# A change to a kernel

A Trainium2 kernel in Tile. Each change is traced through the code before it is run; then its result is given, and at the end why.

## The inputs

The reference program's inputs, by name, type and shape:

~~~text
L0_attn_x: float32 [4, 512, 128]
L0_attn_w_qkv: float32 [384, 128]
L0_attn_b_qkv: float32 [384]
L0_attn_w_out: float32 [128, 128]
L0_attn_b_out: float32 [128]
L0_ffn_Wg: float32 [128, 8]
L0_ffn_W1: float32 [8, 128, 256]
L0_ffn_b1: float32 [8, 256]
L0_ffn_W2: float32 [8, 256, 128]
L0_ffn_b2: float32 [8, 128]
L0_c: float32 [4, 128]
L0_wmod: float32 [128, 768]
L1_attn_Wq: float32 [128, 128]
L1_attn_Wk: float32 [128, 128]
L1_attn_Wv: float32 [128, 128]
L1_attn_Wo: float32 [128, 128]
L1_attn_bo: float32 [128]
L1_attn_betas: float32 [1, 4, 1, 1]
L1_attn_mem: float32 [4, 32, 32]
L1_attn_z: float32 [4, 32, 1]
L1_ffn_Wqkv: float32 [6, 128, 3072]
L1_ffn_q_scale: float32 [6, 64]
L1_ffn_k_scale: float32 [6, 64]
L1_ffn_Wo: float32 [6, 1024, 128]
L1_ffn_ln_g: float32 [6, 128]
L1_ffn_ln_b: float32 [6, 128]
L1_ffn_W1: float32 [6, 128, 682]
L1_ffn_b1: float32 [6, 682]
L1_ffn_W2: float32 [6, 341, 128]
L1_ffn_b2: float32 [6, 128]
L1_c: float32 [4, 128]
L1_wmod: float32 [128, 768]
~~~

## The kernel

This version passes the check below. Parts that the changes do not touch are left out, as marked.

~~~python
from contextlib import ExitStack
import numpy as np
import concourse.bass as bass
import concourse.tile as tile
from concourse import mybir
from concourse._compat import with_exitstack
F32 = mybir.dt.float32
BF16 = mybir.dt.bfloat16
AF = mybir.ActivationFunctionType
ALU = mybir.AluOpType
AX = mybir.AxisListType
PSUM = bass.MemoryType.PSUM
B, S, D = 4, 512, 128
P = 128
NT = B * S
TB = S // P
H0, HD0 = 16, 8
KA = HD0 + 2
E, FH = 8, 256
# ... lines 20 to 31 stand in the diff
def adaln_kernel(ctx: ExitStack, tc: tile.TileContext, a: dict):
    nc = tc.nc
    mm = nc.tensor.matmul
    tr = nc.tensor.transpose
    act = nc.scalar.activation
    vec, pool_e = nc.vector, nc.gpsimd
    const = ctx.enter_context(tc.tile_pool(name="const", bufs=1))
    state = ctx.enter_context(tc.tile_pool(name="state", bufs=1))
    ln = ctx.enter_context(tc.tile_pool(name="ln", bufs=2))
    def load(src, shape, name, pool=const, q=None, **kw):
        t = pool.tile(list(shape), F32, name=name, **kw)
        (q or nc.sync).dma_start(t, src)
        return t
    xT = [load(a["xT"][:, b * S : (b + 1) * S], [P, S], f"xT{b}", state) for b in range(B)]
    zT = [state.tile([P, S], F32, name=f"zT{b}") for b in range(B)]
    ident = load(a["ident"], [P, P], "ident")
# ... lines 48 to 57 stand in the diff
    pool_e.memset(ones_w, 1.0)
    mhalf = const.tile([P, 2 * HW], F32, name="mhalf")
    pool_e.memset(mhalf, -0.5)
    wls = [ctx.enter_context(tc.tile_pool(name="wl0", bufs=1))]
    early = ctx.enter_context(ExitStack())
    w0 = early.enter_context(tc.tile_pool(name="w0", bufs=1))
    wa = early.enter_context(tc.tile_pool(name="wa", bufs=1))
    conds = [
        (load(a[f"c{n}T"], [P, B], f"cT{n}", wa), load(a[f"wmod{n}"], [P, 6 * D], f"wmod{n}", wa))
        for n in range(2)
    ]
    wqk = load(a["wqk0"], [P, 2, 4, P], "wqk0", w0)
    wv = load(a["wv0"], [P, D], "wv0", w0)
    bv = w0.tile([P, D], F32, name="bv0")
    nc.sync.dma_start(bv, a["bv0"].broadcast_to([P, D]))
    wo0 = load(a["wo0"], [P, D], "wo0", w0)
    bo0 = load(a["bo0"], [P, 1], "bo0", w0)
    wg = load(a["wg"], [P, E], "wg", wa)
    ew1 = load(a["ew1"], [P, E, FH], "ew1", wa)
    ew2 = load(a["ew2"], [P, E, 2, D], "ew2", wa, nc.scalar)
    eb1 = load(a["eb1"], [P, E, 2], "eb1", wa)
    eb2 = load(a["eb2"], [E, D], "eb2", wa)
    sel = load(a["sel"], [E, E, P], "sel", wa)
    low = wa.tile([P, E, E], F32, name="low")
    nc.sync.dma_start(low, a["low"].broadcast_to([P, E, E]))
    wqkv1 = load(a["wqkv1"], [P, 3, D], "wqkv1", wa)
    wo1 = load(a["wo1"], [P, D], "wo1", wa)
    bo1 = load(a["bo1"], [P, 1], "bo1", wa)
    gb = wa.tile([P, H1], F32, name="gb1")
    nc.sync.dma_start(gb, a["betas"].broadcast_to([P, H1]))
    mz = wa.tile([P, D + H1], F32, name="mz")
    pool_e.memset(mz, 0.0)
    for h in range(H1):
        r = slice(h * HD1, (h + 1) * HD1)
        nc.sync.dma_start(mz[r, h * HD1 : (h + 1) * HD1], a["mem"][h])
        nc.sync.dma_start(mz[r, D + h : D + h + 1], a["z"][h])
# ... lines 94 to 114 stand in the diff
        xc = ln.tile([P, S], F32, name="ln_xc")
        vec.tensor_tensor(xc, src, pm, ALU.subtract)
        sq = ln.tile([P, S], F32, name="ln_sq")
        act(sq, xc, AF.Square)
        yield
        pv = ps.tile([P, S], F32, name="ln_ps", tag="small")
        for t in range(TB):
            mm(pv[:, t : t + 1], sq[:, t * P : (t + 1) * P], mean_w[:, 0:1], start=True, stop=True)
        rs = ln.tile([P, TB], F32, name="ln_rs")
        vec.tensor_scalar(rs, pv[:, 0:TB], EPS, None, ALU.add)
        rp = ln.tile([P, TB], F32, name="ln_rp")
        pool_e.tensor_tensor(rp, rs, mhalf[:, 0:TB], ALU.pow)
        dg = ln.tile([P, TB, P], F32, name="ln_dg")
        vec.tensor_tensor(
            dg,
            ident.unsqueeze(1).broadcast_to([P, TB, P]),
            rp.unsqueeze(2).broadcast_to([P, TB, P]),
            ALU.mult,
        )
        yield
        pb = ps.tile([P, S], F32, name="ln_ps", tag="small")
        mm(pb, ones_w, dg.rearrange("p t q -> p (t q)"), start=True, stop=True)
        xn = ln.tile([P, S], F32, name="ln_xn")
        vec.tensor_tensor(xn, xc, pb, ALU.mult)
        pool_e.tensor_scalar(out, xn, scale, bias, ALU.mult, ALU.add)
        yield
    def run(pieces):
        for _ in pieces:
            pass
    def modulation(layer, ps):
        cT, wm = conds[layer]
        e = const.tile([P, B], F32, name=f"mod_e{layer}")
        act(e, cT, AF.Exp, scale=-1.0)
        vec.tensor_scalar(e, e, 1.0, None, ALU.add)
        vec.reciprocal(e, e)
        sl = const.tile([P, B], F32, name=f"mod_s{layer}")
        vec.tensor_tensor(sl, cT, e, ALU.mult)
        pm = ps.tile([P, S], F32, name="mod_ps", tag="small")
        for i in range(6):
            mm(pm[:, i * B : (i + 1) * B], wm[:, i * D : (i + 1) * D], sl, start=True, stop=True)
        mod = const.tile([P, 6, B], F32, name=f"mod{layer}")
        vec.tensor_copy(mod.rearrange("p s b -> p (s b)"), pm[:, 0 : 6 * B])
        for i in (1, 4):
            vec.tensor_scalar(mod[:, i, :], mod[:, i, :], 1.0, None, ALU.add)
        for i in (2, 5):
            g = mod[:, i, :]
            sg = const.tile([P, B], F32, name=f"mod_sg{layer}{i}")
            vec.tensor_scalar(sg, g, 0.0, 2.0, ALU.is_ge, ALU.mult)
            vec.tensor_scalar(sg, sg, -1.0, None, ALU.add)
            ab = const.tile([P, B], F32, name=f"mod_ab{layer}{i}")
            vec.scalar_tensor_tensor(ab, g, -1.0, g, ALU.mult, ALU.max)
            vec.tensor_scalar(ab, ab, 0.25, None, ALU.max)
            vec.tensor_tensor(g, sg, ab, ALU.mult)
        return mod
    def col(mod, i, b):
        return mod[:, i, b : b + 1]
    def pipeline(units, stages):
        last = max(lag for _, lag in stages)
        for i in range(len(units) + last):
            for f, lag in stages:
                if 0 <= i - lag < len(units):
                    f(units[i - lag])
    with ExitStack() as ph:
        io = ph.enter_context(tc.tile_pool(name="io0", bufs=2))
        work = ph.enter_context(tc.tile_pool(name="work0", bufs=2))
        ps = ph.enter_context(tc.tile_pool(name="ps0", bufs=1, space=PSUM))
        ps_s = ph.enter_context(tc.tile_pool(name="ps0s", bufs=3, space=PSUM))
        ps_o = ph.enter_context(tc.tile_pool(name="ps0o", bufs=1, space=PSUM))
        ph.enter_context(tc.manual_schedule(engines={mybir.EngineType.PE}))
        mod0 = modulation(0, ps)
        sb = load(a["sb0"], [P, 2, 5], "sb0", w0)
        hTs, proj, peak, sums, pend = {}, {}, {}, {}, []
# ... lines 187 to 189 left out
        def project(b):
            hT = hTs.pop(b)
            qk = io.tile([P, 2, 4, S], F32, name="qk0")
            for j in range(4):
                pp = ps_s.tile([P, 2, S], F32, name="s0", tag="s")
                for w in range(2):
                    mm(pp[:, w, :], wqk[:, w, j, :], hT, start=True, stop=True)
                vec.tensor_scalar(
                    qk[:, 0, j, :], pp[:, 0, :], sb[:, 0, 1 + j : 2 + j], sb[:, 0, 0:1], ALU.add, ALU.mult
                )
                act(qk[:, 1, j, :], pp[:, 1, :], AF.Identity, bias=sb[:, 1, 1 + j : 2 + j])
            for g in range(4):
                r = 32 * g + HD0
                for w, row in ((0, r + 1), (1, r)):
                    nc.sync.dma_start(qk[row : row + 1, w, :, :], a["pos0"][w : w + 1])
            pv = ps.tile([P, S], F32, name="pv0", tag="small")
            for t in range(TB):
                mm(pv[:, t * P : (t + 1) * P], hT[:, t * P : (t + 1) * P], wv, start=True, stop=True)
            v = io.tile([P, TB, H0 + 3, HD0 + 1], F32, name="v0")
            pool_e.memset(v[:, :, H0:, :], 0.0)
            pool_e.memset(v[:, :, 0:H0, HD0 : HD0 + 1], 1.0)
            for t in range(TB):
                vec.tensor_tensor(
                    v[:, t, 0:H0, 0:HD0],
                    pv[:, t * P : (t + 1) * P].rearrange("p (h d) -> p h d", h=H0),
                    bv.rearrange("p (h d) -> p h d", h=H0),
                    ALU.add,
                )
            proj[b] = qk, v.rearrange("p t h d -> p t (h d)")
        def scores(n, masks, left, right):
            ss = [ps_s.tile([P, 2, S], F32, name="s0", tag="s") for _ in range(2)]
# ... lines 221 to 229 left out
        def maxima(unit, qb):
            b, j = unit
            qk = proj[b][0]
            if qb == 0:
                peak[unit] = work.tile([P, 4, TB], F32, name="nm0", bufs=3)
            kl = (qb + 1) * P
            ss = scores(
# ... lines 237 to 243 left out
        def shift(unit):
            b, j = unit
            pt = ps.tile([P, S], F32, name="nt0", tag="small")
# ... lines 247 to 255 left out
        def weights(unit, kb):
            b, j = unit
            qk = proj[b][0]
            k0 = kb * P
            ss = scores(
# ... lines 261 to 265 left out
            pp = []
# ... lines 267 to 271 left out
        def values():
            unit, kb, pp = pend.pop(0)
            b, j = unit
            if kb == 0:
                sums[unit] = ps_o.tile([P, S], F32, name="o0")
            o, k0 = sums[unit], kb * P
            for u in range(2):
                for x in range(2):
                    g = 2 * u + x
                    h0 = (4 * g + j) * (HD0 + 1)
                    mm(
# ... lines 283 to 287 left out
                        skip_group_check=True,
# ... lines 289 to 295 left out
        def merge(b):
            os_ = [sums.pop((b, j)) for j in range(4)]
            oT = work.tile([P, S], F32, name="oT0", bufs=1)
            for t in range(TB):
                ts = slice(t * P, (t + 1) * P)
                pt = ps.tile([P, 4, P], F32, name="ot0", tag="small")
# ... lines 302 to 313 left out
            py = ps.tile([P, S], F32, name="py0", tag="small")
# ... lines 315 to 319 left out
        later = []
        def piece():
            while later:
                try:
                    next(later[0])
                    return
                except StopIteration:
                    later.pop(0)
# ... lines 328 to 330 left out
        units = [(b, j) for b in range(B) for j in range(4)]
# ... lines 332 to 358 left out
    with ExitStack() as ph:
        io = ph.enter_context(tc.tile_pool(name="io0f", bufs=2))
        work = ph.enter_context(tc.tile_pool(name="work0f", bufs=3))
        ps = ph.enter_context(tc.tile_pool(name="ps0f", bufs=2, space=PSUM))
        ps_h = ph.enter_context(tc.tile_pool(name="ps0h", bufs=2, space=PSUM))
        ps_b = ph.enter_context(tc.tile_pool(name="ps0b", bufs=2, space=PSUM))
        ps_o = ph.enter_context(tc.tile_pool(name="ps0fo", bufs=2, space=PSUM))
        for b in range(B):
# ... lines 367 to 400 left out
            po = ps_o.tile([P, S], F32, name="po")
            mm(po, eb2, sT, start=True, stop=False)
            for e in range(E):
                pb = ps_b.tile([P, S], F32, name="pb")
                mm(pb, sel[:, e, :], sT, start=True, stop=True)
                for c in range(2):
# ... lines 407 to 410 left out
                    hs = work.tile([P, S], F32, name="hs")
# ... lines 412 to 414 left out
    with ExitStack() as ph:
        io = ph.enter_context(tc.tile_pool(name="io1", bufs=3))
        work = ph.enter_context(tc.tile_pool(name="work1", bufs=2))
        ps = ph.enter_context(tc.tile_pool(name="ps1", bufs=1, space=PSUM))
        ps_s = ph.enter_context(tc.tile_pool(name="ps1s", bufs=2, space=PSUM))
        ps_o = ph.enter_context(tc.tile_pool(name="ps1o", bufs=3, space=PSUM))
        ph.enter_context(tc.manual_schedule(engines={mybir.EngineType.PE}))
        mod1 = modulation(1, ps)
        g1 = wa.tile([P, H1], F32, name="g1")
        act(g1, gb, AF.Exp, scale=-1.0)
# ... lines 425 to 428 left out
        hTs, proj, peak, shifts, sums, pend = {}, {}, {}, {}, {}, []
        HV = HD1 + 1
# ... lines 431 to 433 left out
        def project(b):
            hT = hTs.pop(b)
            qk = io.tile([P, 2, S], F32, name="qk1")
            pp = ps_s.tile([P, 2, S], F32, name="s1", tag="s")
            for w in range(2):
                mm(pp[:, w, :], wqkv1[:, w, :], hT, start=True, stop=True)
            nc.scalar.copy(qk, pp)
            sq = io.tile([P, S], F32, name="sq1")
            vec.tensor_scalar(sq, qk[:, 0, :], 0.0, None, ALU.min)
            act(sq, sq, AF.Exp)
            vec.scalar_tensor_tensor(sq, qk[:, 0, :], 0.0, sq, ALU.max, ALU.add)
            pv = ps.tile([P, S], F32, name="pv1", tag="small")
            for t in range(TB):
                ts = slice(t * P, (t + 1) * P)
                mm(pv[:, ts], hT[:, ts], wqkv1[:, 2, :], start=True, stop=True)
            v = io.tile([P, TB, H1 + 1, HV], F32, name="v1")
            pool_e.memset(v[:, :, H1, :], 0.0)
            pool_e.memset(v[:, :, 0:H1, HD1:], 1.0)
            vec.tensor_copy(v[:, :, 0:H1, 0:HD1], pv.rearrange("p (t h d) -> p t h d", t=TB, h=H1))
            proj[b] = qk, v.rearrange("p t h d -> p t (h d)"), sq
        rows = [slice(32 * g, 32 * g + 32) for g in range(4)]
        def scores(n, masks, left, right, last):
            ss = [ps_s.tile([P, 2, S], F32, name="s1", tag="s") for _ in range(2)]
# ... lines 457 to 464 left out
        def maxima(b, qb):
            qk = proj[b][0]
# ... lines 467 to 469 left out
            ss = scores(
# ... lines 471 to 478 left out
        def shift(b):
            pt = ps.tile([P, S], F32, name="nt1", tag="small")
# ... lines 481 to 489 left out
        def weights(b, kb):
            qk = proj[b][0]
            k0 = kb * P
            n = S - k0
            ss = scores(
# ... lines 495 to 504 left out
            pp = []
# ... lines 506 to 510 left out
        def values():
            b, kb, pp = pend.pop(0)
            if kb == 0:
                sums[b] = [ps_o.tile([P, S], F32, name="o1") for _ in range(2)]
            k0 = kb * P
            for u in range(2):
                for x in range(2):
                    h0 = (2 * u + x) * HV
                    mm(
# ... lines 520 to 524 left out
                        skip_group_check=True,
# ... lines 526 to 534 left out
        def merge(b):
            os_, sq = sums.pop(b), proj.pop(b)[2]
            oT = work.tile([P, S], F32, name="oT1", bufs=1)
            for t in range(TB):
                ts = slice(t * P, (t + 1) * P)
                pm = ps_o.tile([P, S], F32, name="pm1", tag="o1")
                mm(pm[:, 0 : D + H1], sq[:, ts], mz, start=True, stop=True)
                pt = ps.tile([P, 4, 64], F32, name="ot1", tag="small")
                for u in range(2):
                    tr(pt[:, 2 * u : 2 * u + 2, :].rearrange("p h e -> p (h e)"), os_[u][:, ts], ident)
                ra = work.tile([P, H1, 1], F32, name="ra1")
                vec.reciprocal(ra, pt[:, :, HD1 : HD1 + 1])
                vec.tensor_tensor(ra, ra, g1c.unsqueeze(2), ALU.mult)
                rm = work.tile([P, H1], F32, name="rm1")
                vec.tensor_scalar(rm, pm[:, D : D + H1], 1e-6, None, ALU.add)
                vec.reciprocal(rm, rm)
                vec.tensor_tensor(rm, rm, g1, ALU.mult)
                oa = work.tile([P, H1, HD1], F32, name="oa1")
                vec.tensor_tensor(oa, pt[:, :, 0:HD1], ra.broadcast_to([P, H1, HD1]), ALU.mult)
                om = work.tile([P, H1, HD1], F32, name="om1")
                vec.tensor_tensor(
                    om,
                    pm[:, 0:D].rearrange("p (h d) -> p h d", h=H1),
                    rm.unsqueeze(2).broadcast_to([P, H1, HD1]),
                    ALU.mult,
                )
                vec.tensor_tensor(oa, oa, om, ALU.add)
                yield
                to = ps.tile([P, S], F32, name="to1", tag="small")
                tr(to[:, 0:P], oa.rearrange("p h d -> p (h d)"), ident)
                nc.scalar.copy(oT[:, ts], to[:, 0:P])
                yield
            py = ps.tile([P, S], F32, name="py1", tag="small")
            mm(py, wo1, oT, start=True, stop=True)
            y = io.tile([P, S], F32, name="y1", bufs=2)
            vec.tensor_scalar(y, py, bo1, col(mod1, 2, b), ALU.add, ALU.mult)
            pool_e.tensor_tensor(xT[b], xT[b], y, ALU.add)
            yield
            yield from layernorm(xT[b], ps, col(mod1, 4, b), col(mod1, 3, b), zT[b])
        later = []
        def piece():
            while later:
                try:
                    next(later[0])
                    return
                except StopIteration:
                    later.pop(0)
        def drain():
            while later:
                piece()
        steps = [(b, t) for b in range(B) for t in range(TB)]
        LAG = TB + 2
        for i in range(len(steps) + LAG):
            if i < len(steps):
                b, t = steps[i]
                if t == 0:
                    if b == 0:
                        later.insert(0, norm_in(0))
                    while b not in hTs or (later and getattr(later[0], "gi_code", None) is norm_in.__code__):
                        piece()
                    project(b)
                    if b + 1 < B:
                        later.insert(0, norm_in(b + 1))
                maxima(b, t)
            if i % TB == 0 and 0 < i <= len(steps):
                shift(steps[i - 1][0])
            else:
                piece()
            if pend:
                values()
            if i >= LAG:
                weights(*steps[i - LAG])
            piece()
            piece()
        while pend:
            values()
        drain()
# ... lines 612 to 819 stand in the diff
    sel[np.arange(E), np.arange(E)] = 1.0
    low = (np.arange(E)[None, :] < np.arange(E)[:, None]).astype(f)[None]
# ... lines 822 to 836 stand in the diff
    o["xT"] = i["L0_attn_x"].reshape(NT, D).T
    for n in range(2):
        o[f"c{n}T"] = i[f"L{n}_c"].T
        o[f"wmod{n}"] = i[f"L{n}_wmod"]
    w, bq = i["L0_attn_w_qkv"], i["L0_attn_b_qkv"]
    wqk, sb = np.zeros((D, 2, 4, P), f), np.zeros((P, 2, 5), f)
    for g in range(4):
        r = 32 * g
        sb[r : r + HD0, 0, 0], sb[r : r + HD0, 1, 0] = 1.0 / np.sqrt(f(HD0)), 1.0
        sb[r + HD0, 0, :], sb[r + HD0 + 1 : r + HD0 + 3, 1, :] = 1.0, 1.0
    for x in range(2):
        for h in range(H0):
            g, j = divmod(h, 4)
            r = slice(x * D + h * HD0, x * D + (h + 1) * HD0)
            wqk[:, x, j, 32 * g : 32 * g + HD0] = w[r].T
            sb[32 * g : 32 * g + HD0, x, 1 + j] = bq[r]
    o["wqk0"], o["sb0"] = wqk, sb
    o["wv0"], o["bv0"] = w[2 * D :].T, bq[None, 2 * D :]
    o["wo0"], o["bo0"] = i["L0_attn_w_out"].T, i["L0_attn_b_out"][:, None]
    o["wg"] = i["L0_ffn_Wg"]
    o["ew1"] = i["L0_ffn_W1"].transpose(1, 0, 2)
    o["ew2"] = i["L0_ffn_W2"].reshape(E, 2, P, D).transpose(2, 0, 1, 3)
    o["eb1"] = i["L0_ffn_b1"].reshape(E, 2, P).transpose(2, 0, 1)
    o["eb2"] = i["L0_ffn_b2"]
# ... lines 861 to 869 stand in the diff
    prm[:, :, 6], prm[:, :, 7], prm[:, :, 8] = i["L1_ffn_ln_g"], i["L1_ffn_ln_b"], i["L1_ffn_b2"]
    o["prm"] = prm
    return {k: np.ascontiguousarray(v) for k, v in o.items()}
def kernel(**inputs):
    import concourse.bacc as bacc
    from concourse.bass_utils import run_bass_kernel_spmd
    arrays = _layout({k: np.asarray(v) for k, v in inputs.items()})
    nc = bacc.Bacc("TRN2", target_bir_lowering=False, num_devices=1)
    args = {
        k: nc.dram_tensor(f"in_{k}_dram", v.shape, mybir.dt.from_np(v.dtype), kind="ExternalInput").ap()
        for k, v in arrays.items()
    }
    args["outT"] = nc.dram_tensor("out_0_dram", (D, NT), F32, kind="ExternalOutput").ap()
    with tile.TileContext(nc) as tc:
        adaln_kernel(tc, args)
    r = run_bass_kernel_spmd(nc, [{f"in_{k}_dram": v for k, v in arrays.items()}], core_ids=[0])
    return np.ascontiguousarray(r.results[0]["out_0_dram"].T).reshape(B, S, D)
~~~

## The check

Each version is built for the chip and then run in the instruction-level simulator with its race detector on. The run must end, and the outputs must be finite and agree with the reference within bounds. A version can fail by a data race, a semaphore race, a deadlock, NaN or inf, wrong values, a read of memory that it has not written, or a refusal by the build. The simulator fills memory that was never written with NaN and refuses most reads of bytes that still belong to an earlier tile. Tile gives a tile its slot at its first write; tiles of one tag take their slots in the order in which the code first writes them, while other ready work may be reordered; a deadlock over slots is found when the kernel is built.

## Change 1, to the kernel above

~~~diff
--- before.py
+++ after.py
@@ -20,12 +20,13 @@
 H1, HD1 = 4, 32
 DEPTH, HW, HDW, WIN = 6, 16, 64, 32
 INNER = HW * HDW
-NHP = HW // 2
+NG = HW // 4
 DI = int(D * 4 * 2 / 3)
 FCH = [(c * P, min(P, DI - c * P)) for c in range((DI + P - 1) // P)]
 HALF = HDW // 2
-GQ = 2 * WIN
-GK = 3 * WIN
+NWIN = S // WIN
+UW = NWIN // 2
+GK = 2 * WIN
 EPS = 1e-5
 NEG = -1e30
 @with_exitstack
@@ -48,10 +49,10 @@
     ident_b = const.tile([P, P], BF16, name="ident_b")
     vec.tensor_copy(ident_b, ident)
     cmask_b = const.tile([P, P], BF16, name="cmask_b")
-    wmask_b = const.tile([P, 2, 4, GK], BF16, name="wmask_b")
+    wmask_b = const.tile([P, 2, UW, GK], BF16, name="wmask_b")
     with tc.tile_pool(name="masks", bufs=1) as mp:
         vec.tensor_copy(cmask_b, load(a["cmask"], [P, P], "cmask_f", mp))
-        pool_e.tensor_copy(wmask_b, load(a["wmask"], [P, 2, 4, GK], "wmask_f", mp))
+        pool_e.tensor_copy(wmask_b, load(a["wmask"], [P, 2, UW, GK], "wmask_f", mp))
     mean_w = const.tile([P, P], F32, name="mean_w")
     pool_e.memset(mean_w, 1.0 / D)
     ones_w = const.tile([P, P], F32, name="ones_w")
@@ -94,21 +95,14 @@
     def load_layer(l):
         wl = wls[l % 2]
         wqkv = load(a["Wqkv"][l], [P, 3 * INNER], "wqkv2", wl)
-        wo = load(a["Wo"][l].rearrange("(h p) d -> p h d", p=P), [P, NHP, D], "wo2", wl)
+        wo = load(a["Wo"][l].rearrange("(h p) d -> p h d", p=P), [P, 2 * NG, D], "wo2", wl)
         w1 = load(a["W1"][l], [P, 2 * DI], "w12", wl)
         w2 = wl.tile([P, len(FCH), D], F32, name="w22")
         for c, (r0, m) in enumerate(FCH):
             nc.sync.dma_start(w2[0:m, c, :], a["W2"][l, r0 : r0 + m, :])
-        prm = load(a["prm"][l], [P, 9], "prm", wl)
-        scl = wl.tile([P, 2, 2, HDW], F32, name="scl")
-        for w, nm in enumerate(("q_scale", "k_scale")):
-            row = a[nm][l : l + 1, :]
-            nc.scalar.dma_start(scl[:, w, 0, :], row.broadcast_to([P, HDW]))
-            nc.scalar.dma_start(scl[:, w, 1, 0:HALF], row[:, HALF:].broadcast_to([P, HALF]))
-            nc.scalar.dma_start(scl[:, w, 1, HALF:], row[:, 0:HALF].broadcast_to([P, HALF]))
-        return wqkv, wo, w1, w2, prm, scl
+        prm = load(a["prm"][l], [P, 13], "prm", wl)
+        return wqkv, wo, w1, w2, prm
     layers = {0: load_layer(0)}
-    rope = load(a["rope"], [P, 4, TB, HDW], "rope", const)
     def layernorm(src, ps, scale, bias, out):
         pm = ps.tile([P, S], F32, name="ln_ps", tag="small")
         mm(pm, mean_w, src, start=True, stop=True)
@@ -612,208 +606,271 @@
     early.close()
     with ExitStack() as ph:
         wls.append(ph.enter_context(tc.tile_pool(name="wl1", bufs=1)))
-        qkp = ph.enter_context(tc.tile_pool(name="qkp", bufs=2))
-        ktp = ph.enter_context(tc.tile_pool(name="ktp", bufs=3))
+        cst = ph.enter_context(tc.tile_pool(name="cst2", bufs=1))
         work = ph.enter_context(tc.tile_pool(name="work2", bufs=2))
-        att = ph.enter_context(tc.tile_pool(name="att", bufs=3))
+        one = ph.enter_context(tc.tile_pool(name="one2", bufs=1))
+        cel = ph.enter_context(tc.tile_pool(name="cel2", bufs=3))
+        att = ph.enter_context(tc.tile_pool(name="att2", bufs=3))
         ps_a = ph.enter_context(tc.tile_pool(name="ps2a", bufs=2, space=PSUM))
-        ps = ph.enter_context(tc.tile_pool(name="ps2", bufs=2, space=PSUM))
-        ps_t = ph.enter_context(tc.tile_pool(name="ps2t", bufs=2, space=PSUM))
-        for l in range(DEPTH):
-            wqkv, wo, w1, w2, prm, scl = layers.pop(l)
-            if l + 1 < DEPTH:
-                layers[l + 1] = load_layer(l + 1)
-            rt = wls[l % 2].tile([P, 4, TB, HDW], F32, name="rt")
-            for k in range(4):
-                pool_e.tensor_tensor(
-                    rt[:, k],
-                    rope[:, k],
-                    scl[:, k // 2, k % 2, :].unsqueeze(1).broadcast_to([P, TB, HDW]),
-                    ALU.mult,
-                )
-            blocks = [(b, t) for b in range(B) for t in range(TB)]
-            live, units = {}, {}
-            def rotate(n, w):
-                b, t = blocks[n]
-                if w == 0:
-                    d = live[n] = {"qr": [None, None]}
-                    if t == 0:
-                        xs = work.tile([P, WIN + S], F32, name="xs", tag="xs")
-                        pool_e.memset(xs[:, 0 : WIN + 1], 0.0)
-                        nc.scalar.copy(xs[0:64, WIN:], zT[b][0:64, :])
-                        nc.scalar.copy(xs[64:P, WIN + 1 :], zT[b][64:P, 0 : S - 1])
-                        d["xs"] = xs
-                        d["oT"] = [work.tile([P, 4, S], F32, name="oT2", bufs=3) for _ in range(2)]
-                    else:
-                        d["xs"], d["oT"] = live[n - 1]["xs"], live[n - 1]["oT"]
-                    d["ss"] = att.tile([P, 2 * HW], F32, name="ss")
-                    d["rn"] = att.tile([P, 2 * HW], F32, name="rn")
-                d = live[n]
-                hs = slice(w * HW, (w + 1) * HW)
-                ss, rn = d["ss"][:, hs], d["rn"][:, hs]
-                lhs = d["xs"][:, WIN + t * P : WIN + (t + 1) * P]
-                pq = ps_a.tile([P, 2, S], F32, name="pq", tag="pa")
-                for c in range(2):
-                    c0 = w * INNER + c * S
-                    mm(pq[:, c, :], lhs, wqkv[:, c0 : c0 + S], start=True, stop=True)
-                pqh = pq.rearrange("p c (h d) -> p (c h) d", d=HDW)
-                t2 = work.tile([P, HW, HDW], F32, name="t2")
-                act(t2, pqh, AF.Square)
-                vec.reduce_sum(ss, t2, axis=AX.X)
-                vec.tensor_scalar(ss, ss, 1e-24, None, ALU.max)
-                pool_e.tensor_tensor(rn, ss, mhalf[:, hs], ALU.pow)
-                qn = work.tile([P, HW, HDW], F32, name="qn")
-                vec.tensor_tensor(qn, pqh, rn.unsqueeze(2).broadcast_to([P, HW, HDW]), ALU.mult)
-                t1 = work.tile([P, HW, HDW], F32, name="t1")
-                vec.tensor_tensor(
-                    t1, qn, rt[:, 2 * w, t, :].unsqueeze(1).broadcast_to([P, HW, HDW]), ALU.mult
-                )
-                for lo, hi in ((0, HALF), (HALF, 0)):
-                    pool_e.tensor_tensor(
-                        t2[:, :, lo : lo + HALF],
-                        qn[:, :, hi : hi + HALF],
-                        rt[:, 2 * w + 1, t, lo : lo + HALF].unsqueeze(1).broadcast_to([P, HW, HALF]),
-                        ALU.mult,
-                    )
-                pool_e.tensor_tensor(t1, t1, t2, ALU.add)
-                d["qr"][w] = t1.rearrange("p h d -> p (h d)")
-            def turn_qk(n):
-                d = live[n]
-                qT = qkp.tile([P, NHP, P], F32, name="qT")
-                kT = ktp.tile([P, NHP, WIN + P], F32, name="kT")
-                if blocks[n][1] == 0:
-                    pool_e.memset(kT[:, :, 0:WIN], 0.0)
-                else:
-                    nc.scalar.copy(kT[:, :, 0:WIN], live[n - 1]["kT"][:, :, P : P + WIN])
-                for w, dst in ((0, qT), (1, kT[:, :, WIN:])):
-                    for u in range(2):
-                        pt = ps_t.tile([P, 4, P], F32, name="pt2", tag="pt")
-                        for x in range(4):
-                            hp = 4 * u + x
-                            tr(pt[:, x, :], d["qr"][w][:, hp * P : (hp + 1) * P], ident)
-                        nc.scalar.copy(dst[:, 4 * u : 4 * u + 4, :], pt)
-                d["qT"], d["kT"], d["v"] = qT, kT, [None, None]
-            def project_v(n, g):
-                d = live[n]
-                k0 = blocks[n][1] * P + g * GQ
-                pv = ps_a.tile([P, 2, S], F32, name="pv2", tag="pa")
-                for c in range(2):
-                    c0 = 2 * INNER + c * S
-                    mm(pv[0:GK, c, :], d["xs"][:, k0 : k0 + GK], wqkv[:, c0 : c0 + S], start=True, stop=True)
-                v = att.tile([GK, INNER], F32, name="v2", bufs=2)
-                nc.scalar.copy(v, pv[0:GK].rearrange("p c n -> p (c n)"))
-                d["v"][g] = v
-            def local_scores(unit):
-                n, g, u = unit
-                if g == 0 and u == 0:
-                    turn_qk(n)
-                    if n + 1 < len(blocks):
-                        rotate(n + 1, 0)
-                if g == 1 and u == 0 and n + 1 < len(blocks):
-                    rotate(n + 1, 1)
-                d, q0 = live[n], g * GQ
-                first = 1 if blocks[n][1] == 0 and g == 0 else 0
-                s = ps.tile([P, 4, GK], F32, name="s2", tag="small")
-                mm(s, ident_b, wmask_b[:, first], start=True, stop=False, skip_group_check=True)
-                for x in range(4):
-                    for h2 in range(2):
-                        r = slice(64 * h2, 64 * h2 + 64)
+        ps_s = ph.enter_context(tc.tile_pool(name="ps2s", bufs=1, space=PSUM))
+        ps_t = ph.enter_context(tc.tile_pool(name="ps2t", bufs=1, space=PSUM))
+        ps_o = ph.enter_context(tc.tile_pool(name="ps2o", bufs=1, space=PSUM))
+        ps_m = ph.enter_context(tc.tile_pool(name="ps2m", bufs=1, space=PSUM))
+        ph.enter_context(tc.manual_schedule(engines={mybir.EngineType.PE}))
+        rope = load(a["rope"], [P, 4, S], "rope", cst)
+        nsel = load(a["nsel"], [P, 32], "nsel", cst)
+        eps_t = cst.tile([P, 1], F32, name="eps_t")
+        pool_e.memset(eps_t, EPS)
+        nsh_t = cst.tile([P, 1], F32, name="nsh_t")
+        pool_e.memset(nsh_t, float(8.0 * np.log(2.0)))
+        cells = [(l, b, j) for l in range(DEPTH) for b in range(B) for j in range(NG)]
+        live, shifted = {}, {}
+        def shift_in(b, name):
+            xs = work.tile([P, S], F32, name=name)
+            pool_e.memset(xs[64:P, 0:1], 0.0)
+            nc.scalar.copy(xs[0:64, :], zT[b][0:64, :])
+            nc.scalar.copy(xs[64:P, 1:], zT[b][64:P, 0 : S - 1])
+            return xs
+        def project(n, w):
+            l, b, j = cells[n]
+            wqkv, prm = layers[l][0], layers[l][4]
+            if w == 1:
+                if j == 0:
+                    shifted[b] = shift_in(b, "xs")
+                live[n] = {"sq": {}}
+            d = live[n]
+            pq = ps_a.tile([P, 2, S], F32, name="pq", tag="pa")
+            for h in range(2):
+                c0 = w * INNER + (2 * j + h) * P
+                mm(pq[:, h, :], wqkv[:, c0 : c0 + P], shifted[b], start=True, stop=True)
+            sq = d["sq"][w] = work.tile([P, 2, S], F32, name="sq")
+            act(sq, pq, AF.Square)
+            if w == 0:
+                r = d["q"] = cel.tile([P, 2, S], F32, name="qr", bufs=2)
+            else:
+                kt = d["k"] = cel.tile([P, 2, WIN + S], F32, name="kr", bufs=2)
+                pool_e.memset(kt[:, :, 0:WIN], 0.0)
+                r = kt[:, :, WIN:]
+            u = work.tile([P, 2, S], F32, name="ur", bufs=1)
+            for h in range(2):
+                g = prm[:, 9 + 2 * w + h : 10 + 2 * w + h]
+                vec.scalar_tensor_tensor(r[:, h, :], pq[:, h, :], g, rope[:, 2 * w, :], ALU.mult, ALU.mult)
+                vec.scalar_tensor_tensor(u[:, h, :], pq[:, h, :], g, rope[:, 2 * w + 1, :], ALU.mult, ALU.mult)
+            pool_e.tensor_tensor(r[:, 0, :], r[:, 0, :], u[:, 1, :], ALU.subtract)
+            pool_e.tensor_tensor(r[:, 1, :], r[:, 1, :], u[:, 0, :], ALU.add)
+        def norms(n):
+            d = live[n]
+            nb = ps_m.tile([P, S // 2], F32, name="nb", tag="m")
+            for h in range(2):
+                for w in range(2):
+                    for x in range(2):
+                        c = 32 * (2 * w + x)
                         mm(
-                            s[r, x, :],
-                            d["qT"][r, 4 * u + x, q0 : q0 + GQ],
-                            d["kT"][r, 4 * u + x, q0 : q0 + GK],
-                            start=False,
-                            stop=(x == 3),
+                            nb[c : c + 32, :],
+                            nsel,
+                            d["sq"][w][:, h, x * (S // 2) : (x + 1) * (S // 2)],
+                            start=(h == 0),
+                            stop=(h == 1),
                             skip_group_check=True,
                         )
-                nm = att.tile([P, 4], F32, name="nm2")
-                vec.reduce_max(nm, s, axis=AX.X, negate=True)
-                p = att.tile([P, 4, GK], F32, name="p2")
-                sm = att.tile([P, 4], F32, name="sm2")
-                for x in range(4):
-                    act(p[:, x, :], s[:, x, :], AF.Exp, bias=nm[:, x : x + 1], accum_out=sm[:, x : x + 1])
-                vec.reciprocal(sm, sm)
-                vec.tensor_tensor(p, p, sm.unsqueeze(2).broadcast_to([P, 4, GK]), ALU.mult)
-                units[unit] = p
-            def local_turn(unit):
-                n, g, u = unit
-                if u == 0:
-                    project_v(n, g)
-                p = units[unit]
-                pp = ps_t.tile([P, 4, P], F32, name="pp2", tag="pt")
-                for x in range(4):
-                    tr(pp[0:GK, x, :], p[:, x, :], ident)
-                pT = att.tile([GK, 4, P], F32, name="pT2")
-                vec.tensor_copy(pT, pp[0:GK])
-                units[unit] = pT
-            def local_values(unit):
-                n, g, u = unit
-                d, pT = live[n], units.pop(unit)
-                b, t = blocks[n]
-                k0 = t * P + g * GQ
-                po = ps_t.tile([P, 4, GQ], F32, name="po2", tag="pt")
-                for x in range(4):
-                    for h2 in range(2):
-                        h0 = (2 * (4 * u + x) + h2) * HDW
+            rn = att.tile([P, S // 2], F32, name="rn", bufs=2)
+            vec.tensor_scalar(rn, nb, 1e-24, None, ALU.max)
+            act(rn, rn, AF.Ln, scale=65536.0)
+            act(rn, rn, AF.Exp, scale=-0.5, bias=nsh_t)
+            rb = work.tile([P, 2, S], F32, name="rb", bufs=1)
+            for w in range(2):
+                for x in range(2):
+                    c = 32 * (2 * w + x)
+                    nc.sync.dma_start(
+                        rb[:, w, x * (S // 2) : (x + 1) * (S // 2)],
+                        rn[c : c + 4, :].unsqueeze(1).broadcast_to([4, 32, S // 2]),
+                    )
+            kt, qt = d["k"][:, :, WIN:], d["q"]
+            pool_e.tensor_tensor(kt, kt, rb[:, 1, :].unsqueeze(1).broadcast_to([P, 2, S]), ALU.mult)
+            vec.tensor_tensor(qt, qt, rb[:, 0, :].unsqueeze(1).broadcast_to([P, 2, S]), ALU.mult)
+        def project_v(n):
+            l, b, j = cells[n]
+            c0 = 2 * INNER + j * 4 * HDW
+            pv = ps_a.tile([P, TB, 4 * HDW], F32, name="pv2", tag="pa")
+            for t in range(TB):
+                mm(
+                    pv[:, t, :],
+                    shifted[b][:, t * P : (t + 1) * P],
+                    layers[l][0][:, c0 : c0 + 4 * HDW],
+                    start=True,
+                    stop=True,
+                )
+            vs = work.tile([P, TB, 4 * HDW], F32, name="vs", bufs=1)
+            nc.scalar.copy(vs, pv)
+            v = live[n]["v"] = cel.tile([P, UW, 4 * HDW], F32, name="vd", bufs=2)
+            pool_e.memset(v[0:32, 0, :], 0.0)
+            nc.sync.dma_start(v[64:P, 0::2, :], vs[0:64])
+            nc.sync.dma_start(v[64:P, 1::2, :], vs[64:P])
+            nc.sync.dma_start(v[0:64, 1::2, :], vs[32:96])
+            nc.sync.dma_start(v[32:64, 0::2, :], vs[0:32])
+            nc.sync.dma_start(v[0:32, 2::2, :], vs[96:P, 0 : TB - 1])
+        def local_scores(n, u):
+            d = live[n]
+            q, k = d["q"], d["k"]
+            s = ps_s.tile([P, UW, GK], F32, name="s2")
+            mm(s, ident_b, wmask_b[:, 1 if u == 0 else 0], start=True, stop=False, skip_group_check=True)
+            for i in range(UW):
+                t0 = (u * UW + i) * WIN
+                for h in range(2):
+                    for x in range(4):
+                        r = slice(32 * x, 32 * x + 32)
                         mm(
-                            po[64 * h2 : 64 * h2 + 64, x, :],
-                            d["v"][g][:, h0 : h0 + HDW],
-                            pT[:, x, 64 * h2 : 64 * h2 + 64],
+                            s[r, i, :],
+                            q[r, h, t0 : t0 + WIN],
+                            k[r, h, t0 : t0 + GK],
+                            start=False,
+                            stop=(h == 1),
+                            skip_group_check=True,
+                        )
+            nm = att.tile([P, UW], F32, name="nm2")
+            vec.reduce_max(nm, s, axis=AX.X)
+            p = att.tile([P, UW, GK], F32, name="p2")
+            vec.tensor_tensor(p, s, nm.unsqueeze(2).broadcast_to([P, UW, GK]), ALU.subtract)
+            act(p, p, AF.Exp)
+            sm = att.tile([P, UW], F32, name="sm2")
+            vec.reduce_sum(sm, p, axis=AX.X)
+            vec.reciprocal(sm, sm)
+            vec.tensor_tensor(p, p, sm.unsqueeze(2).broadcast_to([P, UW, GK]), ALU.mult)
+            d["p", u] = p
+        def local_turn(n, u):
+            p = live[n].pop(("p", u))
+            pt = ps_t.tile([P, 4, P], F32, name="pt2")
+            for i in range(4):
+                tr(pt[:, i, :], p[:, 2 * i : 2 * i + 2, :].rearrange("p w k -> p (w k)"), ident)
+            pT = att.tile([P, 4, P], F32, name="pT2", bufs=2)
+            nc.scalar.copy(pT, pt)
+            live[n]["pT", u] = pT
+        def local_values(n, u):
+            d = live[n]
+            pT = d.pop(("pT", u))
+            po = ps_o.tile([P, 2, UW, WIN], F32, name="po2")
+            for w in range(2):
+                r = slice(64 * w, 64 * w + 64)
+                for i in range(4):
+                    for x in range(4):
+                        c = 64 * (x % 2)
+                        mm(
+                            po[c : c + 64, x // 2, 2 * i + w, :],
+                            d["v"][r, 4 * u + i, 64 * x : 64 * x + 64],
+                            pT[r, i, 32 * x : 32 * x + 32],
                             start=True,
                             stop=True,
                         )
-                vec.tensor_copy(d["oT"][u][:, :, k0 : k0 + GQ], po)
-                if t == TB - 1 and g == 1 and u == 1:
-                    py = ps.tile([P, S], F32, name="py2", tag="small")
-                    for hp in range(NHP):
-                        mm(
-                            py,
-                            wo[:, hp, :],
-                            d["oT"][hp // 4][:, hp % 4, :],
-                            start=(hp == 0),
-                            stop=(hp == NHP - 1),
+            if u == 0:
+                d["o"] = att.tile([P, 2, S], F32, name="oT2", bufs=2)
+            nc.scalar.copy(d["o"][:, :, u * (S // 2) : (u + 1) * (S // 2)], po.rearrange("p h w q -> p h (w q)"))
+        def output(n):
+            l, b, j = cells[n]
+            py = ps_m.tile([P, S], F32, name="py2", tag="m")
+            for hp in range(2):
+                mm(py, layers[l][1][:, 2 * j + hp, :], live[n]["o"][:, hp, :], start=(hp == 0), stop=(hp == 1))
+            vec.tensor_tensor(zT[b], zT[b], py, ALU.add)
+            del live[n]
+            if j == NG - 1:
+                later.append(feed(l, b))
+        def feed(l, b):
+            _, _, w1, w2, prm = layers[l]
+            xs = shift_in(b, "xsf")
+            pm = ps_m.tile([P, S], F32, name="lm", tag="m")
+            mm(pm, mean_w, xs, start=True, stop=True)
+            xc = one.tile([P, S], F32, name="l_xc")
+            vec.tensor_tensor(xc, xs, pm, ALU.subtract)
+            sq = one.tile([P, S], F32, name="l_sq")
+            act(sq, xc, AF.Square)
+            yield
+            pv = ps_m.tile([P, S], F32, name="lv", tag="m")
+            mm(pv, mean_w, sq, start=True, stop=True)
+            act(sq, pv, AF.Ln, bias=eps_t)
+            act(sq, sq, AF.Exp, scale=-0.5)
+            vec.tensor_tensor(xc, xc, sq, ALU.mult)
+            xn = one.tile([P, S], F32, name="l_xn")
+            pool_e.tensor_scalar(xn, xc, prm[:, 6:7], prm[:, 7:8], ALU.mult, ALU.add)
+            yield
+            ge = [one.tile([P, S], F32, name=f"ge{c}") for c in range(3)]
+            def hidden(pieces):
+                t = ps_a.tile([P, 2, S], F32, name="phf", tag="pa")
+                for y, (w, c) in enumerate(pieces):
+                    r0, m = FCH[c]
+                    mm(t[0:m, y, :], w1[:, w * DI + r0 : w * DI + r0 + m], xn, start=True, stop=True)
+                for y, (w, c) in enumerate(pieces):
+                    m = FCH[c][1]
+                    if w == 1:
+                        act(ge[c][0:m], t[0:m, y, :], AF.Gelu, bias=prm[0:m, 3 + c : 4 + c])
+                for y, (w, c) in enumerate(pieces):
+                    m = FCH[c][1]
+                    if w == 0:
+                        vec.scalar_tensor_tensor(
+                            ge[c][0:m], t[0:m, y, :], prm[0:m, c : c + 1], ge[c][0:m], ALU.add, ALU.mult
                         )
-                    vec.tensor_tensor(zT[b], zT[b], py, ALU.add)
-            rotate(0, 0)
-            rotate(0, 1)
-            pipeline(
-                [(n, g, u) for n in range(len(blocks)) for g in range(2) for u in range(2)],
-                [(local_scores, 0), (local_turn, 1), (local_values, 2)],
-            )
-            def normed(b):
-                xs = work.tile([P, S], F32, name="xsf", tag="xs")
-                pool_e.memset(xs[64:P, 0:1], 0.0)
-                nc.scalar.copy(xs[0:64, :], zT[b][0:64, :])
-                nc.scalar.copy(xs[64:P, 1:], zT[b][64:P, 0 : S - 1])
-                xn = work.tile([P, S], F32, name="xnf")
-                run(layernorm(xs, ps, prm[:, 6:7], prm[:, 7:8], xn))
-                live[b] = xn
-            def feed(b):
-                xn = live[b]
-                py = ps_t.tile([P, S], F32, name="pyf", tag="pt")
-                for c, (r0, m) in enumerate(FCH):
-                    ph1 = ps_a.tile([P, 2, S], F32, name="phf", tag="pa")
-                    for w in range(2):
-                        mm(ph1[0:m, w, :], w1[:, w * DI + r0 : w * DI + r0 + m], xn, start=True, stop=True)
-                    ge = work.tile([P, S], F32, name="ge")
-                    act(ge[0:m], ph1[0:m, 1, :], AF.Gelu, bias=prm[0:m, 3 + c : 4 + c])
-                    vec.scalar_tensor_tensor(
-                        ge[0:m], ph1[0:m, 0, :], prm[0:m, c : c + 1], ge[0:m], ALU.add, ALU.mult
-                    )
-                    mm(py, w2[0:m, c, :], ge[0:m], start=(c == 0), stop=(c == len(FCH) - 1))
-                vec.scalar_tensor_tensor(zT[b], py, prm[:, 8:9], zT[b], ALU.add, ALU.add)
-            pipeline(list(range(B)), [(normed, 0), (feed, 1)])
-        for b in range(B):
-            vec.scalar_tensor_tensor(xT[b], zT[b], col(mod1, 5, b), xT[b], ALU.mult, ALU.add)
-            nc.sync.dma_start(a["outT"][:, b * S : (b + 1) * S], xT[b])
+            hidden([(1, 0), (1, 1)])
+            hidden([(1, 2), (0, 2)])
+            yield
+            hidden([(0, 0), (0, 1)])
+            yield
+            py = ps_m.tile([P, S], F32, name="pyf", tag="m")
+            for y, c in enumerate((2, 0, 1)):
+                m = FCH[c][1]
+                mm(py, w2[0:m, c, :], ge[c][0:m], start=(y == 0), stop=(y == 2))
+            vec.scalar_tensor_tensor(zT[b], py, prm[:, 8:9], zT[b], ALU.add, ALU.add)
+            if l == DEPTH - 1:
+                vec.scalar_tensor_tensor(xT[b], zT[b], col(mod1, 5, b), xT[b], ALU.mult, ALU.add)
+                nc.sync.dma_start(a["outT"][:, b * S : (b + 1) * S], xT[b])
+            yield
+        later = []
+        def piece():
+            while later:
+                try:
+                    next(later[0])
+                    return
+                except StopIteration:
+                    later.pop(0)
+        NC = len(cells)
+        for n in range(-1, NC + 1):
+            nx = n + 1 if n + 1 < NC else None
+            here = 0 <= n < NC
+            if nx is not None:
+                l, b, j = cells[nx]
+                if b == 1 and j == 0 and l + 1 < DEPTH:
+                    layers[l + 1] = load_layer(l + 1)
+                project(nx, 1)
+            if here:
+                local_scores(n, 0)
+            if n > 0:
+                local_turn(n - 1, 1)
+            if nx is not None:
+                project(nx, 0)
+            piece()
+            if n > 0:
+                local_values(n - 1, 1)
+            if nx is not None:
+                norms(nx)
+            if n > 0:
+                output(n - 1)
+            if here:
+                local_scores(n, 1)
+            if nx is not None:
+                project_v(nx)
+            if here:
+                local_turn(n, 0)
+            piece()
+            if here:
+                local_values(n, 0)
+        while later:
+            piece()
 def _constants():
     f = np.float32
     i, j = np.arange(P)[:, None], np.arange(P)[None, :]
     cmask = np.where(j <= i, 0.0, NEG).astype(f)
-    q, k = (np.arange(P) % GQ)[:, None], np.arange(GK)[None, :]
+    q, k = (np.arange(P) % WIN)[:, None], np.arange(GK)[None, :]
     band = (q <= k) & (k <= q + WIN)
-    wm = np.stack([np.where(band, 0.0, NEG), np.where(band & (k >= WIN), 0.0, NEG)], 1)
-    wmask = np.broadcast_to(wm[:, :, None, :], (P, 2, 4, GK)).astype(f)
+    wmask = np.empty((P, 2, UW, GK), f)
+    wmask[:] = np.where(band, 0.0, NEG)[:, None, None, :]
+    wmask[:, 1, 0] = np.where(band & (k >= WIN), 0.0, NEG)
     t = np.arange(S, dtype=f)
     pos = np.broadcast_to(np.stack([-t, t])[:, None, :], (2, 4, S))
     sel = np.zeros((E, E, P), f)
@@ -822,15 +879,22 @@
     half = np.arange(0, HDW, 2, dtype=f)
     inv_freq = (f(1.0) / f(10000.0) ** (half / f(HDW))).astype(f)
     fr = (t[:, None] * inv_freq[None, :]).astype(f)
-    fr = np.concatenate([fr, fr], -1)
     base = ((half + f(0.4 * HDW)) / f(1.4 * HDW)).astype(f)
     power = ((t - f(S // 2)) / f(WIN // 2)).astype(f)
     sc = (base[None, :] ** power[:, None]).astype(f)
-    sc = np.concatenate([sc, sc], -1)
-    sign = np.where(np.arange(HDW) < HDW // 2, f(-1.0), f(1.0))
-    tabs = [np.cos(fr) * sc * f(8.0), np.sin(fr) * sign * sc * f(8.0), np.cos(fr) / sc, np.sin(fr) * sign / sc]
-    rope = np.stack([x.astype(f).reshape(TB, P, HDW).transpose(1, 0, 2) for x in tabs], 1)
-    return {"ident": np.eye(P, dtype=f), "cmask": cmask, "wmask": wmask, "pos0": pos, "sel": sel, "low": low, "rope": rope}
+    tabs = [np.cos(fr) * sc * f(8.0), np.sin(fr) * sc * f(8.0), np.cos(fr) / sc, np.sin(fr) / sc]
+    rope = np.stack([np.tile(x.astype(f).T, (4, 1)) for x in tabs], 1)
+    nsel = (np.arange(P)[:, None] // 32 == np.arange(32)[None, :] % 4).astype(f)
+    return {
+        "ident": np.eye(P, dtype=f),
+        "cmask": cmask,
+        "wmask": wmask,
+        "pos0": pos,
+        "sel": sel,
+        "low": low,
+        "rope": rope,
+        "nsel": nsel,
+    }
 def _layout(i):
     f = np.float32
     o = _constants()
@@ -861,9 +925,15 @@
     o["wqkv1"] = np.stack([i[f"L1_attn_W{x}"].T for x in "qkv"], 1)
     o["wo1"], o["bo1"] = i["L1_attn_Wo"].T, i["L1_attn_bo"][:, None]
     o["betas"], o["mem"], o["z"] = i["L1_attn_betas"].reshape(1, H1), i["L1_attn_mem"], i["L1_attn_z"]
-    for n in ("Wqkv", "q_scale", "k_scale", "Wo", "W1", "W2"):
+    for n in ("Wo", "W1", "W2"):
         o[n] = i[f"L1_ffn_{n}"]
-    prm = np.zeros((DEPTH, P, 9), f)
+    w = i["L1_ffn_Wqkv"].reshape(DEPTH, D, 3, NG, 4, 2, HALF)
+    w = np.concatenate([w[:, :, :2].swapaxes(4, 5).reshape(DEPTH, D, -1), w[:, :, 2].reshape(DEPTH, D, -1)], 2)
+    o["Wqkv"] = w
+    prm = np.zeros((DEPTH, P, 13), f)
+    for n in range(2):
+        for h in range(2):
+            prm[:, :, 9 + 2 * n + h] = np.tile(i[f"L1_ffn_{'qk'[n]}_scale"][:, h * HALF : (h + 1) * HALF], (1, 4))
     for c, (r0, m) in enumerate(FCH):
         prm[:, :m, c] = i["L1_ffn_b1"][:, r0 : r0 + m]
         prm[:, :m, 3 + c] = i["L1_ffn_b1"][:, DI + r0 : DI + r0 + m]
~~~

### Trace

1. Hunks in order.
- Constants: `NG`=4, `NWIN`=16, `UW`=8, `GK`=64; `NHP` and `GQ` go.
- `wmask_b` becomes [P,2,8,64].
- `load_layer`: `wo` stays [P,8,D], `prm` grows to 13 columns, `scl` and the early `rope` load go.
- Last phase rewritten: SBUF pools `cst2`, `work2`, `one2`, `cel2`, `att2`; PSUM pools `ps2a` (tag "pa"), `ps2s`, `ps2t`, `ps2o`, `ps2m` (tag "m"); a manual PE order; a cell loop over (l,b,j).
- Host side: new `wmask`, `rope` [P,4,S], `nsel`, permuted `Wqkv`, scales in `prm[:, :, 9:13]`.

2. PSUM banks. "pa": `pq` [2,512] f32 is 2 banks, `pv2` [4,256] is 2 banks, two slots give 4. `s2` is 8×64×4 = 2048 B, 1 bank. `pt2` 1 bank. `po2` is 2×8×32×4 = 2048 B, 1 bank. "m" 1 bank. The total is 8 of 8 and fits.

3. SBUF bytes per partition in the last phase.
- `const`: ident 512, ident_b 256, cmask_b 256, wmask_b 2048, mean_w 512, ones_w 512, mhalf 128, mod tiles about 600: about 4.8 KiB.
- `state` 16 KiB. `ln`: xc, sq, dg, xn at 2 KiB × 2 slots, about 16.1 KiB.
- `wl0`, `wl1`: 12288+4096+2728+1536+52, about 20.3 KiB each, 40.6 KiB.
- `cst2` about 8.2 KiB.
- `work2`: xs 4, sq 8, ur 4, rb 4, vs 4, xsf 4 = 28 KiB.
- `one2` 6×2 = 12 KiB.
- `cel2`: qr 8, kr 8.5, vd 16 = 32.5 KiB.
- `att2`: rn 2, p2 6, pT2 4, oT2 8, about 20.3 KiB.
The sum is about 178.5 KiB against about 208 usable, a margin near 30 KiB.

4. Row tiles in `local_scores`. `s` is one bank. For x = 0..3, `q[r,...]` and `k[r,...]` start at partition 32x, and the output `s[r, i, :]` starts at 32x as well. So the row tile varies, but each one writes its own quadrant. The Trainium skill, page "PSUM — Partial Sum Buffer", states that TensorE writes from different row tiles of one tiling mode into one bank × quadrant raise a collision. Here quadrant x is written only by row tile x, after the full-array mask matmul with `start=True`. The old code ran the same diagonal with 64-row tiles. Accumulation: the mask sets all 512 columns on four quadrants, and both h passes add. A checker that works by whole bank could object, so this stays a lesser suspicion.

5. Row tiles in `local_values`. `po` is a single bank. The operands `d["v"][r, ...]` and `pT[r, ...]` use `r = slice(64 * w, 64 * w + 64)`, so w=0 is row tile 0 and w=1 is row tile 64. The output is `po[c : c + 64, x // 2, 2 * i + w, :]` with c = 64·(x%2).
- w=0: x=0,2 write partitions 0–63, x=1,3 write 64–127, windows 0,2,4,6.
- w=1: the same partitions, windows 1,3,5,7.
- Last of w=0 (i=3): x=2 writes quadrants 0–1, x=3 writes quadrants 2–3, from rows 0–63.
- First of w=1 (i=0): x=0 writes quadrants 0–1, x=1 writes quadrants 2–3, from rows 64–127.
Does anything stand between the w=0 group and the w=1 group? Both read the same tiles `pT` and `v`, whose writers all come before the w=0 matmuls in the code. The columns are disjoint, so no data dependency links them. They go back to back on TensorE in one tile. The Trainium skill, page "TensorE: Matmul & The Clock Gate", states that matmuls on distinct row groups run concurrently, starting a few ns apart. Two row tiles therefore write one bank × quadrant with queue order only, and Tile gives two TensorE instructions in one tile no more than that. The old `po` matmuls all read from partition 0 (`d["v"][g]`, `pT[:, x, ...]`), one row tile, so this conflict is new. It is met at n=0 in `local_values(0, 0)`.

6. `norms`. All matmuls use full 128-row operands and write four quadrants c = 0, 32, 64, 96. Each `start=True` clears only its own quadrant, so the h=1 pass accumulates correctly. Ln(65536·ss), then exp(−0.5·that + 8 ln2) = ss^−0.5·2^−8·2^8. The floor 1e-24 keeps Ln finite. The `rb` DMA reads `rn[c : c + 4]` with a zero step in dim 1; partition 32g+k receives row c+g, the norm of head g by `nsel`. Whether the builder takes this source pattern is not shown in the printed lines.

7. `vd` coverage. Slot s, half w holds window 2s+w, keys 32(2s+w)−32 onward.
- w=1, even s=2t: tokens 128t..+63, `vs[0:64]`. Odd s: `vs[64:P]`.
- w=0, odd s: tokens 128t+32..95, `vs[32:96]`.
- w=0, even s: rows 32–63 from `vs[0:32]`; rows 0–31 from `vs[96:P, t−1]` for s = 2,4,6; slot 0 from the memset.
Every byte is written once and the indices agree with `pT` rows.

8. Slots. "kr" for n+1 is written at the start of trip n and reuses the slot of n−1, last read in trip n−1. "vd" for n+1 reuses n−1, whose last reader `local_values(n - 1, 1)` is earlier in trip n. "p2" has at most two live: (n−1,1) and (n,0), then (n,0) and (n,1) after the turn. "pT2" alternates. "oT2" of n is written after `output(n - 1)`. Each "m" tile (`nb`, `py2`, `lm`, `lv`, `pyf`) is read within its own piece before the next is written. No cycle shows.

9. `feed` timing. `feed(l, b)` is queued in the trip after the last cell of b, with five pieces at two per trip, one in that first trip. For b=3, cell 16l+15, it is queued in trip 16l+16 and ends in trip 16l+18. `load_layer(l + 2)` into the same pool comes when nx = 16l+20, trip 16l+19, after those reads. `shift_in` for (l+1, 3) comes at trip 16l+27. `layers[l]` is no longer popped, so the lookups hold. `xsf` and `xs` have column 0 of partitions 64–127 set by the memset.

10. `hidden`. FCH sizes are 128, 128, 85. Gelu writes `ge[0]`, `ge[1]`, then `ge[2]` ahead of its multiply; the third call multiplies `ge[0]` and `ge[1]`. `pyf` reads only `[0:m]`. GpSimd touches SBUF only. The VectorE ops take one PSUM input each. `kt[:, :, 0:WIN]` is zeroed, and the first window masks those keys through `wmask[:, 1, 0]`.

11. Weighing. Space, slots, coverage and arithmetic close. The fault that follows from printed lines is step 5: row tiles 0 and 64 write the single bank of `po2` in the same quadrants with no wait between them. Step 4 would come slightly earlier and would be the same class if flagged. A build refusal of the broadcast DMA is possible but unsupported by the printed lines. The forecast is a PSUM bank conflict, though a detector that accepts queue order on TensorE would let the version pass.

Verdict before the run: it fails with a data race (chance of passing: 36 in 100).

### Result

The version failed with a data race.

~~~text
PsumBankConflict: PSUM bank conflict (core 0): PE WRITE(po2_5197) and the earlier PE WRITE(po2_5197) both use PSUM bank 6, partitions 0-31, and nothing orders them: the earlier instruction is PE instruction #3035 and engine PE is only synchronized with PE instructions through #3020. PSUM collision: two Tensor Engine matmuls from different row tiles (stationary operands at SBUF partitions 0 and 64, tiling mode 64x64) write the same PSUM bank quadrant (partitions 0-63 and 0-63) without ordering. The PE array runs different row tiles of one tiling mode concurrently; on trn2 this is NRT error 1004 (PSUM_COLLISION) at 4 or more fp32 columns per matmul and silently wrong sums at 1-2 columns.
Prior Instruction I-5212 :  PE Matmult out=[dt.float32@po2_5197_set+448:[[512, 64], [1, 32]]] in=[dt.float32@pT2_5195_set+448:[[512, 64], [1, 32]], dt.float32@vd_4972_set+896:[[2048, 64], [1, 64]]] start_tensor_calc=True stop_tensor_calc=True tile_size=(64, 64) tile_position=(0, 0) 
Current Instruction I-5214 :  PE Matmult out=[dt.float32@po2_5197_set+32:[[512, 64], [1, 32]]] in=[dt.float32@pT2_5195_set+32768:[[512, 64], [1, 32]], dt.float32@vd_4972_set+131072:[[2048, 64], [1, 64]]] start_tensor_calc=True stop_tensor_calc=True tile_size=(64, 64) tile_position=(64, 0) 
~~~

## Trying a fix

Step 5 found it: `po2` in bank 6 is written from stationary partitions 0 and 64 (I-5212, I-5214) with no order between them. A repair must give each `w` its own bank; sharing two slots with `pt2` keeps the total at eight.

~~~diff
--- before.py
+++ after.py
@@ -614,6 +614,5 @@
         ps_a = ph.enter_context(tc.tile_pool(name="ps2a", bufs=2, space=PSUM))
         ps_s = ph.enter_context(tc.tile_pool(name="ps2s", bufs=1, space=PSUM))
-        ps_t = ph.enter_context(tc.tile_pool(name="ps2t", bufs=1, space=PSUM))
-        ps_o = ph.enter_context(tc.tile_pool(name="ps2o", bufs=1, space=PSUM))
+        ps_t = ph.enter_context(tc.tile_pool(name="ps2t", bufs=2, space=PSUM))
         ps_m = ph.enter_context(tc.tile_pool(name="ps2m", bufs=1, space=PSUM))
         ph.enter_context(tc.manual_schedule(engines={mybir.EngineType.PE}))
@@ -740,5 +739,5 @@
         def local_turn(n, u):
             p = live[n].pop(("p", u))
-            pt = ps_t.tile([P, 4, P], F32, name="pt2")
+            pt = ps_t.tile([P, 4, P], F32, name="pt2", tag="pt")
             for i in range(4):
                 tr(pt[:, i, :], p[:, 2 * i : 2 * i + 2, :].rearrange("p w k -> p (w k)"), ident)
@@ -749,6 +748,9 @@
             d = live[n]
             pT = d.pop(("pT", u))
-            po = ps_o.tile([P, 2, UW, WIN], F32, name="po2")
+            if u == 0:
+                d["o"] = att.tile([P, 2, S], F32, name="oT2", bufs=2)
+            dst = d["o"][:, :, u * (S // 2) : (u + 1) * (S // 2)].rearrange("p h (i w q) -> p h i w q", i=4, w=2)
             for w in range(2):
+                po = ps_t.tile([P, 2, 4, WIN], F32, name="po2", tag="pt")
                 r = slice(64 * w, 64 * w + 64)
                 for i in range(4):
@@ -756,5 +758,5 @@
                         c = 64 * (x % 2)
                         mm(
-                            po[c : c + 64, x // 2, 2 * i + w, :],
+                            po[c : c + 64, x // 2, i, :],
                             d["v"][r, 4 * u + i, 64 * x : 64 * x + 64],
                             pT[r, i, 32 * x : 32 * x + 32],
@@ -762,7 +764,5 @@
                             stop=True,
                         )
-            if u == 0:
-                d["o"] = att.tile([P, 2, S], F32, name="oT2", bufs=2)
-            nc.scalar.copy(d["o"][:, :, u * (S // 2) : (u + 1) * (S // 2)], po.rearrange("p h w q -> p h (w q)"))
+                nc.scalar.copy(dst[:, :, :, w, :], po)
         def output(n):
             l, b, j = cells[n]
~~~

Each `po2` tile now takes matmuls from one row tile, and a slot passes on only after its copy. PSUM stays at 4+1+2+1 = 8 banks. Each `pt2` or `po2` is copied out before two later tiles need its slot, so no cycle appears. The copy restores window 2i+w through three free dims. The risks are that strided form and a later fault, such as wrong values, that the stopped run hid. Chance of passing: 80 in 100.

The patched version passed the check.

The pass confirms that one bank per row tile satisfies the check and keeps the outputs right; the patched version was not run on a chip. It cures the fault. "A repair must give each `w` its own bank" is too strong: a wait between the two row tiles would also do. It gives up the single copy of `po2` and the separate slots of `pt2` and `po2`. No other printed place needs the same mend.

## Why change 1 failed

The deciding rule is in the message and in the Trainium skill, page "PSUM — Partial Sum Buffer": TensorE writes from different row tiles of one tiling mode into one bank and quadrant collide unless software orders them, disjoint columns included. In the earlier kernel every matmul of the last phase's `local_values` read from partition 0, one row tile. The fault is not only the checker's: that page gives error 1004 on the chip at four or more columns; no chip run of this kernel is shown.

The trace in hindsight. Step 5 decided it and holds: it listed both colliding matmuls. The 8 banks of step 2 hold as well, and in this fix the bank for the second row tile came from sharing.

The doubt in step 4 is settled for the checker: the patched version leaves `local_scores` alone and passes. The doubt in step 6 over the broadcast DMA is settled, since the build accepted it. The doubt in step 11 is settled: queue order across the two row tiles of `po2` is not accepted. The margin in step 3 rested on no pool of the left-out lines staying open.

To carry over. When a change makes matmuls take their operands from different start partitions (row tiles), list the PSUM bank and quadrants each one writes. Two row tiles of one tiling mode that write one bank and quadrant can collide even in disjoint columns when nothing but queue order stands between them, so give them different banks or quadrants, or put an explicit wait between them.
